# A change to a kernel

A Trainium2 kernel in raw Bass. Each change is traced through the code before it is run; then its result is given, and at the end why.

## The inputs

From the reference program:

~~~python
kernel_name = 'mk_seq_preln_d2_jaxref_r8_9f075a'
~~~

The reference program's inputs, by name, type and shape:

~~~text
L0_attn_x: float32 [1, 1024, 512]
L0_attn_Wqkv: float32 [512, 384]
L0_attn_bqkv: float32 [384]
L0_attn_Wo: float32 [128, 512]
L0_attn_bo: float32 [512]
L0_ffn_w1: float32 [1792, 512]
L0_ffn_mean_w1: float32 [1792, 512]
L0_ffn_w2: float32 [512, 1792]
L0_ffn_mean_w2: float32 [512, 1792]
L0_ffn_w3: float32 [1792, 512]
L0_ffn_mean_w3: float32 [1792, 512]
L1_attn_q_a_w: float32 [512, 192]
L1_attn_q_a_norm_w: float32 [192]
L1_attn_q_b_w: float32 [192, 6144]
L1_attn_kv_a_w: float32 [512, 128]
L1_attn_kv_a_norm_w: float32 [64]
L1_attn_kv_b_w: float32 [64, 8192]
L1_attn_o_w: float32 [4096, 512]
L1_attn_idx_wq_w: float32 [512, 2048]
L1_attn_idx_wk_w: float32 [512, 128]
L1_attn_idx_weights_w: float32 [512, 16]
L1_ffn_lora_A: float32 [8, 16, 512]
L1_ffn_lora_B: float32 [8, 512, 16]
L1_ffn_W: float32 [512, 512]
L1_ffn_bias: float32 [512]
L1_ffn_lora_weights: float32 [8]
~~~

## The kernel

This version passes the check below. Parts that the changes do not touch are left out, as marked.

~~~python
from contextlib import ExitStack
import numpy as np
import concourse.bass as bass
from concourse import mybir
F32 = mybir.dt.float32
F32R = mybir.dt.float32r
BF16 = mybir.dt.bfloat16
I8 = mybir.dt.int8
ALU = mybir.AluOpType
ACT = mybir.ActivationFunctionType
AXX = mybir.AxisListType.X
P = 128
S = 1024
HID = 512
NT = S // P
NK = HID // P
# ... lines 17 to 19 left out
HEADS, NOPE, ROPE, VD = 32, 128, 64, 128
QKD = NOPE + ROPE
QR, KR = 192, 64
IDXH, IDXD, TOPK = 16, 128, 128
PAIRS = HEADS // 2
LATW = QR + KR + ROPE + IDXH
LORA_N, LORA_R, LORA_SCALE = 8, 16, 2.0
EPS = 1e-5
BIG = 1.0e30
FUTURE = -3.0e38
TAKEN = -3.3e38
WCHUNKS = 2 * NI + 16
ROW_FREE = 9
RING = []
for _c in range(WCHUNKS):
    _slot = _c % 3 if _c < ROW_FREE else (_c - ROW_FREE) % 4
    _users = [_n for _n in range(_c) if RING[_n][0] == _slot]
    RING.append((_slot, _users[-1] if _users else None, len(_users)))
TRI = [P * (t * (t + 1) // 2) for t in range(NT + 1)]
# ... lines 39 to 45 stand in the diff
ATT_ORDER = [(_step[0], int(_step[1:])) for _step in
             "S0 S1 S2 T0 S3 T1 S4 T2 S5 T3 S6 O0 T4 Y0 Y1 S7 Y2 T5 Y3 T6 T7 O1 Y4 Y5 Y6 Y7".split()]
PE_ORDER = """T9 Q0+ S11 T10 V0 S12 T11 Q1+ T12 S13 T13 V1 T14 S14 T15 S15 T16 T17 V2 S0+ T18 T19 S1+ Q2+ T20 T21 S2+ S3+
# ... lines 49 to 53 left out
    S3+ T0+ V3 T1+ R2+ W1 S4+ S5+ T2+ S6+ T3+ S7+ T4+ R3+ T5+ T6+ S8+ T7+ S9+ T8+ S10+ T9+"""
POOL_ORDER = """S8 S9 G0+ S10 S11 S12 R0+ G1+ S13 S14 S15 R1+ S0+ S1+ W0 S2+ G2+ S3+ W1 G3+ S4+ S5+ R2+ S6+ R3+ S7+"""
def steps(order, period):
# ... lines 57 to 63 stand in the diff
LAST_BANKS = (0, 2, 4, 5)
GROUPS = []
for _i in range(16):
# ... lines 67 to 71 left out
def build(nc, x_in, wqkv, bqkv, wo, bo, w1, m1, w2, m2, w3, m3, qa, qan, qb, kva, kvan, kvb, ow,
# ... lines 73 to 75 left out
    with ctx:
        def sem(name):
            return ctx.enter_context(nc.semaphore(name))
        def sbin(scope, name, shape, dt=F32):
            return scope.enter_context(nc.sbuf_tensor(name, shape, dt))
# ... lines 81 to 98 left out
        ps = ctx.enter_context(nc.psum_tensor("ps", [P, 8, 512], F32))
# ... lines 100 to 134 left out
        latT_h = sbin(l_scope, "latT_h", [P, 3, S], F32R)
        latT_l = sbin(l_scope, "latT_l", [P, 2, S], F32R)
        v3 = sbin(l_scope, "v3", [P, NT, 3 * KR], F32R)
        mbias = sbin(l_scope, "mbias", [P, TRI[NT]], BF16)
        cosq = sbin(l_scope, "cosq", [P, S])
        sinq = sbin(l_scope, "sinq", [P, S])
        i_scope = ExitStack()
# ... lines 142 to 147 stand in the diff
        iwq_h = sbin(i_scope, "iwq_h", [P, 2, NK, IDXD], F32R)
        iwq_l = sbin(i_scope, "iwq_l", [P, 2, NK, IDXD], F32R)
        relu = sbin(i_scope, "relu", [P, 2, S])
        acc = sbin(i_scope, "acc", [P, TRI[NT] - P])
        top8 = sbin(i_scope, "top8", [P, 3, 8])
        t_scope = ExitStack()
        lat = sbin(t_scope, "lat", [P, NT, LATW])
        latn = sbin(t_scope, "latn", [P, NT, 384])
        lat_sq = sbin(t_scope, "lat_sq", [P, NT, QR])
        norm_bc = sbin(t_scope, "norm_bc", [P, QR + KR])
        cosk = sbin(t_scope, "cosk", [P, NT, ROPE // 2])
        sink = sbin(t_scope, "sink", [P, NT, ROPE // 2])
        rope_t = sbin(t_scope, "rope_t", [P, 2, NT, ROPE // 2])
# ... lines 161 to 170 left out
        pr_out = sbin(r_scope, "pr_out", [P, 2, 512 + HID])
# ... lines 172 to 174 left out
        lBT = sbin(r_scope, "lBT", [P, HID])
        lc_col = sbin(r_scope, "lc_col", [P, 1])
        lc2_col = sbin(r_scope, "lc2_col", [P, 1])
# ... lines 178 to 195 stand in the diff
        ol_f = sbin(h_scope, "ol_f", [P, 2, 512])
        ol_h = sbin(h_scope, "ol_h", [P, 2, S], F32R)
        ol_l = sbin(h_scope, "ol_l", [P, 2, S], F32R)
        wfin_h, wfin_l = (t[:].rearrange("p a s -> p (a s)").rearrange("p (k n) -> p k n", k=NK)
                          for t in (qc_h[0], qc_l[0]))
        h_scope.close()
        l_scope.close()
        def sems(prefix, names):
            return [sem(prefix + n) for n in names.split()]
        ld_x, ld_a, ld_l, ld_e = sems("ld_", "x a l e")
        ix_slot = sems("ix_", "ld0 ld1 ld2")
        ld_w, row_free = sems("ld_w", "0 1 2 3"), sem("row_free")
        consts, phase, st_out = sem("consts"), sem("phase"), sem("st_out")
        ln_xn, ln_tr, ln_hi, ln_lo = sems("ln_", "xn tr hi lo")
        rs_v, rs_s = sems("rs_", "v s")
        at_w, at_proj, at_q, at_qkv, at_v = sems("at_", "w proj q qkv v")
        at_s, at_max, at_exp, at_tr, at_hi, at_lo = sems("at_", "s max exp tr hi lo")
        at_o, at_ohi, at_ot, at_y, at_x = sems("at_", "o ohi ot y x")
        wt_d, wt_abs, wt_tot = sems("wt_", "d abs tot")
# ... lines 215 to 227 stand in the diff
        en_bias, en_y, en_o = sems("en_", "bias y o")
        block = ctx.enter_context(nc.Block())
        def reach(e, signal, count):
            if count > 0:
                e.wait_ge(signal, count)
        def meet(e, n):
            e.drain().then_inc(phase, 1)
            e.wait_ge(phase, 5 * n)
        def f(ap):
            return ap.bitcast(F32)
        def mm3(pe, dst, lh, ll, rh, rl, start, stop):
            pe.matmul(dst, lh, rl, start=start, stop=False)
            pe.matmul(dst, ll, rh, start=False, stop=False)
            return pe.matmul(dst, lh, rh, start=False, stop=stop)
# ... lines 242 to 247 left out
        def index_tiles(step):
            phase, head = divmod(step, IDXH)
# ... lines 250 to 258 left out
        def acc_of(t):
            return acc[:, TRI[t] - P:TRI[t + 1] - P]
# ... lines 261 to 266 left out
        def ring(chunk):
            slot, width = RING[chunk][0], wt_chunk(chunk)[2]
# ... lines 269 to 272 left out
        def _(sp):
# ... lines 274 to 283 left out
            for chunk in range(WCHUNKS):
# ... lines 285 to 287 left out
                slot = ring(chunk)
# ... lines 289 to 301 left out
                sp.dma_start(slot, ws).then_inc(ld_w[number], 16)
            meet(sp, 1)
            meet(sp, 2)
            for a, w, src in ((0, QR, qa), (QR, KR + ROPE, kva), (QR + KR + ROPE, IDXH, iww)):
                sp.dma_start(wlat_raw[:, :, a:a + w], src.rearrange("(k p) n -> p k n", p=P)).then_inc(lt_ld, 16)
            sp.dma_start(iwq_raw[:, 2], iwk.rearrange("(k p) n -> p k n", p=P)).then_inc(ik_ld, 16)
            def load_index(step):
                if step == 2:
                    sp.wait_ge(ik_w, 1)
                elif step > 2:
                    sp.wait_ge(ix_w, step - 2)
                sp.dma_start(iwq_raw[:, step % 3],
                             iwq.rearrange("(k p) n -> p k n", p=P)[:, :, ds(step % IDXH * IDXD, IDXD)])\
                    .then_inc(ix_slot[step % 3], 16)
            load_index(0)
            load_index(1)
            sp.dma_start(norm_bc[:, 0:QR], row(qan, QR)).then_inc(ld_l, 16)
            sp.dma_start(norm_bc[:, QR:QR + KR], row(kvan, KR)).then_inc(ld_l, 16)
            sp.dma_start(cosk[:], cos_k).then_inc(ld_l, 16)
            sp.dma_start(sink[:], sin_k).then_inc(ld_l, 16)
            sp.dma_start(cosq[:], cos_q).then_inc(ld_l, 16)
            sp.dma_start(sinq[:], sin_q).then_inc(ld_l, 16)
            def load_pair(j):
                reach(sp, pr_t, 2 * j)
                reach(sp, pr_pe, j)
                sp.dma_start(qb_raw[:, 0, :], qb[0:P, ds(j * 2 * QKD, 2 * QKD)]).then_inc(pr_ldq, 16)
                sp.dma_start(qb_raw[0:QR - P, 1, :], qb[P:QR, ds(j * 2 * QKD, 2 * QKD)]).then_inc(pr_ldq, 16)
                sp.dma_start(kvb_raw[:], kvb[:, ds(j * 512, 512)]).then_inc(pr_ldq, 16)
                reach(sp, pr_mm, j)
                sp.dma_start(ow_raw[:], ow[ds(j * 256, 256), :].rearrange("(a p) n -> p a n", p=P)).then_inc(pr_ldo, 16)
            def load_final():
                sp.dma_start(lA_sb[:], lA.rearrange("n r d -> (n r) d")).then_inc(en_ld, 16)
                for k in range(NK):
                    sp.dma_start(lB_sb[:, k, :].rearrange("p (n r) -> p n r", n=LORA_N),
                                 lB[:, tile(k), :].rearrange("n p r -> p n r")).then_inc(en_ld, 16)
                for n in range(LORA_N):
                    sp.dma_start(lc_col[n * LORA_R:(n + 1) * LORA_R, :], row(lcoef[n:n + 1], 1, LORA_R)).then_inc(en_ld, 16)
                sp.dma_start(lW_sb[:], lW.rearrange("(k p) n -> p k n", p=P)).then_inc(en_ld, 16)
            def store_pair(j):
                sp.wait_ge(pr_sp, j + 1)
                part = f(pr_hl[:])
                sp.dma_start(wq_d[:, 0:P, ds(j * 256, 256)].rearrange("m p n -> p m n"), part[:, :, 0:256])\
                    .then_inc(pr_st, 16)
                sp.dma_start(wq_d[:, P:QR, ds(j * 256, 256)].rearrange("m p n -> p m n"),
# ... lines 346 to 374 stand in the diff
                    sp.dma_start(f(dst[:, slot, 0, :]), wq_d[m, 0:P, cols]).then_inc(hd_ldq[slot], 16)
                    sp.dma_start(f(dst[0:KR, slot, 1, :]), wq_d[m, P:QR, cols]).then_inc(hd_ldq[slot], 16)
                sp.dma_start(f(wq_h[KR:P, slot, 1, :]), wq_d[0, P:QR, cols]).then_inc(hd_ldq[slot], 16)
# ... lines 378 to 386 stand in the diff
                    load_wq(pair + 1)
                if pair >= 2:
                    sp.wait_ge(hd_y, 4 * pair)
                load_wuvo(pair)
            sp.wait_ge(hd_s, 16 * (PAIRS - 1))
            for m, dst in enumerate((wfin_h, wfin_l)):
                sp.dma_start(f(dst).rearrange("p k n -> p (k n)"), wfin_d[m]).then_inc(ld_e, 16)
# ... lines 394 to 400 left out
        def _(pool):
# ... lines 402 to 407 left out
            for chunk in range(WCHUNKS):
                m, s, width = wt_chunk(chunk)
                slot = ring(chunk)
                pool.wait_ge(ld_w[RING[chunk][0]], 32 * (RING[chunk][2] + 1))
                pool.tensor_tensor(slot, slot, base[m][:, s * width:(s + 1) * width], ALU.subtract).then_inc(wt_d, 1)
# ... lines 413 to 417 left out
            pool.tensor_tensor(wlat_l[:], wlat_raw[:], f(wlat_h[:]), ALU.subtract).then_inc(lt_w, 1)
# ... lines 419 to 421 left out
            pool.tensor_tensor(iwq_l[:, 1], iwq_raw[:, 2], f(iwq_h[:, 1]), ALU.subtract).then_inc(ik_w, 1)
# ... lines 423 to 426 left out
            def index_weights_lo(step):
                pool.wait_ge(ix_wh, step + 1)
                pool.tensor_tensor(iwq_l[:, step % 2], iwq_raw[:, step % 3], f(iwq_h[:, step % 2]),
                                   ALU.subtract).then_inc(ix_w, 1)
            def drop_later(phase):
                pool.wait_ge(ix_acc, (48, 80, 112)[phase])
                for t in INDEX_TILES[phase]:
# ... lines 434 to 439 stand in the diff
                pool.tensor_tensor(pr_hl[:, 1, :], pr_out[:, j % 2, :], f(pr_hl[:, 0, :]), ALU.subtract)\
# ... lines 441 to 461 stand in the diff
                    if kind == "S":
                        w = (i % NT + 1) * P
                        pool.wait_ge(hd_rec, 8 * p + i // 2 + 1)
# ... lines 465 to 479 stand in the diff
                        pool.tensor_tensor(ol_l[:, p % 2, c], ol_f[:, i, :], f(ol_h[:, p % 2, c]), ALU.subtract)\
                            .then_inc(hd_olo, 1)
            for period in range(-1, PAIRS):
                head_period(period)
            meet(pool, 4)
            pool.wait_ge(ld_e, 48)
            for t in range(NT):
                pool.wait_ge(ln_xn, NT * 3 + t + 1)
                pool.tensor_tensor(xt(t), xt(t), row_bc[:], ALU.add).then_inc(en_bias, 1)
        @block.scalar
        def _(act):
            COPY = ACT.Copy
# ... lines 492 to 494 left out
            def norm_hi(l, after=None):
                for t in range(NT):
                    act.wait_ge(ln_tr, NT * l + t + 1)
                    act.activation(xn_h[:, :, tile(t)], ps[:, t % 2, :].rearrange("p (k s) -> p k s", k=NK),
                                   COPY).then_inc(ln_hi, 1)
# ... lines 500 to 502 left out
            def weight_chunk():
# ... lines 504 to 507 left out
                slot = ring(chunk)
# ... lines 509 to 524 left out
            for kind, i in ATT_ORDER:
# ... lines 526 to 532 left out
                elif kind == "T":
                    for c in range(2):
                        act.wait_ge(at_tr, 2 * i + c + 1)
                        act.activation(pTx_h[:, 4 * c:4 * c + 4, tile(i % 4)],
                                       ps[:, 4 + c, :].rearrange("p (k s) -> p k s", k=4), COPY).then_inc(at_hi, 1)
                    weight_chunk()
                elif kind == "O":
                    act.wait_ge(at_o, i + 1)
                    act.activation(oT[:, 0, :], ps[:, 6, :], COPY).then_inc(at_ohi, 1)
# ... lines 542 to 549 left out
            def weight_hi(g, par, k):
                act.wait_ge(ff_tr, 3 * g + k + 1)
                act.activation(wc_h[:, par, k, :], ps[:, 6 + (3 * par + k) % 2, :], COPY).then_inc(ff_hi, 1)
            for half in range(2):
                for k in range(3):
                    weight_hi(half * NI, 0, k)
                def step(s, par, last=False):
# ... lines 557 to 564 left out
                    act.activation(hT_h[:, par, :], hf[:], COPY).then_inc(ff_hhi, 1)
# ... lines 566 to 574 left out
            def lat_evict(t):
                act.wait_ge(lt_mm, t + 1)
                act.activation(lat[:, t, :], ps[:, 2 + t % 4, 0:LATW], COPY).then_inc(lt_ev, 1)
            for t in range(NT):
                act.wait_ge(ln_tr, NT * 2 + t + 1)
                act.activation(xn_h[:, :, tile(t)], ps[:, t % 2, :].rearrange("p (k s) -> p k s", k=NK),
                               COPY).then_inc(ln_hi, 1)
# ... lines 582 to 585 left out
            for b in range(2):
                act.wait_ge(ik_mm, b + 1)
                act.activation(ikT_h[:, b * 512:(b + 1) * 512], ps[:, b, :], COPY).then_inc(ik_hi, 1)
            def lat_hi(t):
                act.wait_ge(lt_tr, t + 1)
                act.activation(latT_h[:, :, tile(t)], ps[:, 6 + t % 2, 0:3 * P].rearrange("p (k s) -> p k s", k=3),
                               COPY).then_inc(lt_hi, 1)
# ... lines 593 to 598 stand in the diff
                if step == 1:
                    act.wait_ge(ik_mm, 2)
                reach(act, ix_q, step - 1)
                act.activation(iwq_h[:, step % 2], iwq_raw[:, step % 3], COPY).then_inc(ix_wh, 1)
# ... lines 603 to 608 left out
            def pair_transposed(j):
                act.wait_ge(pr_t, 2 * j + 1)
                act.activation(kvbT[:].rearrange("p a n -> p (a n)"), ps[:, 6, 0:4 * KR], COPY).then_inc(pr_tev, 1)
                act.wait_ge(pr_t, 2 * j + 2)
                act.activation(qbT[:].rearrange("p a n -> p (a n)"), ps[:, 7, 0:2 * QR], COPY).then_inc(pr_tev, 1)
                reach(act, pr_sp, j - 1)
                for k, parts in ((0, P), (1, QR - P)):
                    rot = qb_raw[0:parts, k, :].rearrange("p (h r) -> p h r", h=2)[:, :, NOPE:QKD]\
# ... lines 617 to 619 left out
            def pair_evict(j):
                act.wait_ge(pr_mm, j + 1)
                for k, parts in ((0, P), (1, QR - P)):
                    src = ps[0:parts, 6, 256 + P * k:256 + P * k + P]
# ... lines 624 to 630 left out
                act.activation(pr_hl[:, 0, :], pr_out[:, j % 2, :], COPY).then_inc(pr_ev, 1)
# ... lines 632 to 635 left out
            for step in range(STEPS):
                if step + 1 < STEPS:
                    index_hi(step + 1)
                if step + 3 < STEPS:
                    index_weights_hi(step + 3)
# ... lines 641 to 647 stand in the diff
                if step == 3:
                    sqrt(3, 16)
                if step in PAIR_AT:
                    pair_evict(PAIR_AT[step])
            for j in range(11, PAIRS):
# ... lines 653 to 659 left out
            for k in range(NK):
                act.wait_ge(en_mm, k + 1)
                if k:
                    act.wait_ge(en_lo, k)
# ... lines 664 to 669 stand in the diff
                    if kind == "S":
                        w = (i % NT + 1) * P
                        act.wait_ge(hd_max, 16 * p + i + 1)
                        act.activation(pm[:, i % 4, 0:w], pm[:, i % 4, 0:w], ACT.Exp, bias=smx[:, i:i + 1],
                                       scale=-1.0, accum_out=smx[:, 16 + i:17 + i]).then_inc(hd_exp, 1)
                    elif kind == "T":
# ... lines 676 to 678 left out
                        act.activation(dst[:, 4 * c:4 * c + nk, tile(tq % 4)],
                                       ps[:, 4 + i % 2, 0:nk * P].rearrange("p (k s) -> p k s", k=nk),
                                       COPY).then_inc(hd_hi, 1)
                    elif kind == "V":
                        h, b = divmod(i, 2)
                        mine, other = slice(KR * h, KR * h + KR), slice(KR * (1 - h), KR * (1 - h) + KR)
                        act.wait_ge(hd_o, 4 * p + i + 1)
                        reach(act, hd_olo, 2 * (p - 1) + b + 1)
                        act.activation(ol_f[mine, b, :], ps[other, 6, :], COPY).then_inc(hd_ocp, 1)
                    elif kind == "W":
                        act.wait_ge(hd_of, 4 * p + i + 3)
# ... lines 690 to 699 stand in the diff
            sqrt(4, NT)
            norm_hi(3)
        @block.vector
        def _(dve):
# ... lines 704 to 737 left out
            def norm_lo(l, t):
                dve.wait_ge(ln_hi, NT * l + t + 1)
                dve.tensor_tensor(xn_l[:, :, tile(t)], ps[:, t % 2, :].rearrange("p (k s) -> p k s", k=NK),
                                  f(xn_h[:, :, tile(t)]), ALU.subtract).then_inc(ln_lo, 1)
            def norm_scale(l, t):
                if t >= 2:
                    dve.wait_ge(ln_tr, NT * l + t - 1)
                dve.tensor_scalar(xn_t[:, t % 2, :], xt(t), mv[:, t, 0:1], rs_out[:, t:t + 1],
                                  ALU.subtract, ALU.mult).then_inc(ln_xn, 1)
# ... lines 747 to 777 left out
            for kind, i in ATT_ORDER:
# ... lines 779 to 790 left out
                elif kind == "O":
                    dve.wait_ge(at_ohi, i + 1)
                    dve.tensor_tensor(oT[:, 1, :], ps[:, 6, :], f(oT[:, 0, :]), ALU.subtract).then_inc(at_ot, 1)
                    dve.reciprocal(sm0[:, 3 * NT + 4 * i:3 * NT + 4 * i + 4], sm0[:, 2 * NT + 4 * i:2 * NT + 4 * i + 4])
                    dve.drain()
                else:
                    dve.wait_ge(at_y, i + 1)
                    dve.scalar_tensor_tensor(xt(i), ps[:, 7 - i % 2, :], sm0[:, 3 * NT + i:3 * NT + i + 1], xt(i),
                                             ALU.mult, ALU.add).then_inc(at_x, 1)
# ... lines 800 to 807 left out
            def effective(s, k):
# ... lines 809 to 815 left out
                dve.scalar_tensor_tensor(dst, sg, coef[:, k:k + 1], bs, ALU.mult, ALU.add).then_inc(ff_we, 1)
            def weight_lo(g, par, k):
                dve.wait_ge(ff_hi, 3 * g + k + 1)
                dve.tensor_tensor(wc_l[:, par, k, :], ps[:, 6 + (3 * par + k) % 2, :], f(wc_h[:, par, k, :]),
                                  ALU.subtract).then_inc(ff_lo, 1)
            for half in range(2):
# ... lines 822 to 826 left out
                def step(s, par, ahead=True, last=False):
# ... lines 828 to 834 left out
                    dve.tensor_tensor(hf[:], ps[:, 5, :], silu[:], ALU.mult).then_inc(ff_mul, 1)
                    dve.drain()
                    dve.wait_ge(ff_hhi, g + 1)
                    dve.tensor_tensor(hT_l[:, par, :], hf[:], f(hT_h[:, par, :]), ALU.subtract).then_inc(ff_h, 1)
# ... lines 839 to 850 left out
                for i in range(4):
                    xs = x[:, ds((half * 4 + i) * HID, HID)]
                    dve.wait_ge(ff_y, 4 * half + i + 1)
                    dve.tensor_tensor(xs, xs, ps[:, i, :], ALU.add).then_inc(ff_x, 1)
# ... lines 855 to 860 left out
            for b in range(2):
                c = slice(512 * b, 512 * b + 512)
                dve.wait_ge(ik_hi, b + 1)
                dve.tensor_tensor(ikT_l[:, c], ps[:, b, :], f(ikT_h[:, c]), ALU.subtract).then_inc(ik_lo, 1)
            dve.wait_ge(lt_ev, NT)
            dve.tensor_scalar(iw[:], lat[:, :, QR + KR + ROPE:LATW], float(IDXH) ** -0.5 * float(IDXD) ** -0.5, None,
                              ALU.mult)
# ... lines 868 to 874 stand in the diff
            def lat_means(c, w):
                dve.tensor_reduce(rs_var[:, NT * c:NT * c + NT], lat_sq[:, :, 0:w], AXX, ALU.add)
                dve.drain()
                dve.tensor_scalar(rs_var[:, NT * c:NT * c + NT], rs_var[:, NT * c:NT * c + NT], 1.0 / w, EPS,
                                  ALU.mult, ALU.add)
            def lat_scale(t):
                dve.scalar_tensor_tensor(latn[:, t, 0:QR], lat[:, t, 0:QR], rs_out[:, t:t + 1], norm_bc[:, 0:QR],
                                         ALU.mult, ALU.mult)
                dve.scalar_tensor_tensor(lv[:, t], lat[:, t, QR:QR + KR].rearrange("p (a c) -> p a c", a=2),
# ... lines 884 to 896 stand in the diff
                elif step == 1:
                    lat_means(0, QR)
                elif step == 2:
                    lat_squares(QR, KR)
                    lat_means(1, KR)
                    dve.drain().then_inc(rs_v, 1)
                elif step == 4:
                    newton(3, 16)
                    dve.wait_ge(ld_l, 16 * 6)
                elif step in (5, 6):
# ... lines 907 to 921 stand in the diff
                    dve.wait_ge(lt_hi, t + 1)
                    dve.tensor_tensor(latT_l[:, :, tile(t)],
                                      src[:, 0:3 * P].rearrange("p (k s) -> p k s", k=3)[:, 0:3:2, :],
# ... lines 925 to 935 stand in the diff
                    w = iw[:, t, head:head + 1]
                    dve.wait_ge(ix_r, n + 1)
                    if head == 0:
                        dve.tensor_scalar(acc_of(t), relu_slot(n, (t + 1) * P), w, None, ALU.mult).then_inc(ix_acc, 1)
                    else:
                        dve.wait_ge(ix_acc, n - len(tiles) + 1)
                        dve.scalar_tensor_tensor(acc_of(t), relu_slot(n, (t + 1) * P), w, acc_of(t), ALU.mult, ALU.add)\
                            .then_inc(ix_acc, 1)
            def topk_round(step):
                tiles = index_tiles(step)
# ... lines 946 to 974 stand in the diff
                if last:
                    dve.drain()
                    dve.bn_stats(stats[:, 6 * i:6 * i + 6], xt(i))
            def head_period(period):
                for kind, i, p in steps(DVE_ORDER, period):
                    if kind == "S":
# ... lines 981 to 984 left out
                        dve.tensor_tensor_reduce(out=pm[:, i % 4, 0:w], in0=two_banks(2 * (i % 2), w),
                                                 in1=mbias[:, TRI[t]:TRI[t + 1]], scale=1.0, scalar=3.0 * BIG,
                                                 op0=ALU.add, op1=ALU.min, accum_out=smx[:, i:i + 1])\
                            .then_inc(hd_max, 1)
# ... lines 989 to 991 left out
                    elif kind == "T":
# ... lines 993 to 996 left out
                        dve.tensor_tensor(dl[at], ps[:, 4 + i % 2, 0:nk * P].rearrange("p (k s) -> p k s", k=nk),
                                          f(dh[at]), ALU.subtract).then_inc(hd_lo, 1)
                    elif kind == "V":
                        h, b = divmod(i, 2)
                        r = slice(KR * h, KR * h + KR)
# ... lines 1002 to 1014 stand in the diff
            for period in range(-1, PAIRS):
                head_period(period)
            for i in range(4):
                dve.wait_ge(hd_y, 4 * PAIRS + i + 1)
# ... lines 1019 to 1022 left out
            for t in range(NT + 2):
# ... lines 1024 to 1027 left out
                if t >= 2:
                    dve.wait_ge(en_bias, t - 1)
                    dve.wait_ge(en_y, t - 1)
                    dve.tensor_tensor(xt(t - 2), xt(t - 2), ps[:, 2 + (t + 1) % 2, :], ALU.add).then_inc(en_o, 1)
        @block.tensor
        def _(pe):
# ... lines 1034 to 1165 left out
            def index_project(step):
# ... lines 1167 to 1170 left out
                else:
                    pe.wait_ge(ix_qlo, step - 1)
                for k in range(NK):
                    last = mm3(pe, ps[:, par, 0:c.stop - c.start], iwq_h[:, par, k, :], iwq_l[:, par, k, :],
                               xn_h[:, k, c], xn_l[:, k, c], k == 0, k == NK - 1)
# ... lines 1176 to 1181 stand in the diff
                for k in range(3):
                    last = pe.transpose(ps[:, 6 + t % 2, tile(k)], latn[:, t, tile(k)], ident[:])
                last.then_inc(lt_tr, 1)
            def index_scores(step):
                par, first = step % 2, INDEX_COLS[step // IDXH][0]
                pe.wait_ge(ix_qlo, step + 1)
# ... lines 1188 to 1222 left out
            for step in range(STEPS):
                if step + 1 < STEPS:
                    index_project(step + 1)
# ... lines 1226 to 1232 stand in the diff
                if step in PAIR_AT:
                    pair_products(PAIR_AT[step])
            for j in range(11, PAIRS):
# ... lines 1236 to 1238 left out
            pe.wait_ge(ix_qlo, STEPS)
# ... lines 1240 to 1242 left out
            pe.wait_ge(ix_r, 7 * IDXH)
            pe.wait_ge(en_bt, 1)
            for k in range(NK):
                for c in range(NK):
# ... lines 1247 to 1252 stand in the diff
                    one = mm3(pe, ps[:, bank, :], ol_h[:, q % 2, tile(i)], ol_l[:, q % 2, tile(i)],
                              wuvo_h[:, q % 2, :], wuvo_l[:, q % 2, :], q == p - 1 or first or last, q == p)
                one.then_inc(hd_y, 1)
            def head_period(period):
                for kind, i, p in steps(PE_ORDER, period):
                    if kind == "S":
                        h, t = divmod(i, NT)
                        w = (t + 1) * P
                        if t % 4 == 0:
                            pe.wait_ge(hd_qlo, 4 * p + i // 4 + 1)
# ... lines 1263 to 1280 left out
                    elif kind == "V":
# ... lines 1282 to 1294 left out
                        for k in range(nk):
                            q = slice(max(0, k - 4 * b) * P, 512)
                            v = v3[:, k, h * KR:h * KR + P]
                            pe.matmul(ps[:, 6, q], v, pl[:, k, q], start=k == 0, stop=False)
# ... lines 1299 to 1321 stand in the diff
                        pe.wait_ge(hd_ldu[p % 2], 32 * (p // 2) + 32)
                        if i == 0:
                            if p + 1 < PAIRS:
                                reach(pe, hd_rc, 4 * (p + 1) + 3)
# ... lines 1326 to 1336 left out
            pe.wait_ge(hd_olo, 2 * PAIRS)
# ... lines 1338 to 1383 left out
~~~

## The check

Each version is built for the chip and then run in the instruction-level simulator with its race detector on. The run must end, and the outputs must be finite and agree with the reference within bounds. A version can fail by a data race, a semaphore race, a deadlock, NaN or inf, wrong values, a read of memory that it has not written, or a refusal by the build. The simulator fills memory that was never written with NaN and refuses most reads of bytes that still belong to an earlier tile.

## Change 1, to the kernel above

~~~diff
--- before.py
+++ after.py
@@ -39,7 +39,7 @@
 INDEX_TILES = ((1, 2, 3), (4, 5), (6, 7))
 INDEX_COLS = ((P, 512), (512, 768), (768, 1024))
 STEPS = 3 * IDXH
-PAIR_AT = {20: 0, 23: 1, 26: 2, 29: 3, 32: 4, 34: 5, 37: 6, 39: 7, 42: 8, 44: 9, 47: 10}
+PAIR_AT = {22: 0, 24: 1, 27: 2, 29: 3, 32: 4, 34: 5, 37: 6, 39: 7, 42: 8, 44: 9, 47: 10}
 LAT_AT = 9
 def ds(start, size):
     return bass.ds(start, size)
@@ -57,7 +57,7 @@
     for step in order.split():
         ahead = step.endswith("+")
         pair = period + ahead
-        if 0 <= pair < PAIRS:
+        if 0 <= pair < PAIRS and (pair or step[0] not in "QGR"):
             yield step[0], int(step[1:-1] if ahead else step[1:]), pair
 Q_BANKS = (7, 7, 7, 3)
 Y_BANKS = (7, 6, 3, 6)
@@ -142,6 +142,7 @@
         iw = sbin(i_scope, "iw", [P, NT, IDXH])
         ikT_h = sbin(i_scope, "ikT_h", [P, S], F32R)
         ikT_l = sbin(i_scope, "ikT_l", [P, S], F32R)
+        iq_f = sbin(i_scope, "iq_f", [P, 2, 384])
         iqT_h = sbin(i_scope, "iqT_h", [P, 2, 384], F32R)
         iqT_l = sbin(i_scope, "iqT_l", [P, 2, 384], F32R)
         iwq_raw = sbin(i_scope, "iwq_raw", [P, 3, NK, IDXD])
@@ -178,18 +179,20 @@
         lW_sb = sbin(r_scope, "lW_sb", [P, NK, HID])
         wf = sbin(r_scope, "wf", [P, HID])
         wf_h = sbin(r_scope, "wf_h", [P, NK, HID], F32R)
-        wf_l = relu[:].rearrange("p a s -> p (a s)").rearrange("p (k n) -> p k n", k=NK).bitcast(F32R)
+        wf_l = pr_out[:].rearrange("p a s -> p (a s)").rearrange("p (k n) -> p k n", k=NK).bitcast(F32R)
         r_scope.close()
         i_scope.close()
         h_scope = ExitStack()
         wq_h = sbin(h_scope, "wq_h", [P, 2, 2, 256], F32R)
         wq_l = sbin(h_scope, "wq_l", [P, 2, 2, 256], F32R)
+        rop = sbin(h_scope, "rop", [P, 2, 2, 512])
+        qc_h0 = sbin(h_scope, "qc_h0", [P, 2, S], F32R)
+        qc_l0 = sbin(h_scope, "qc_l0", [P, 2, S], F32R)
         wuvo_h = sbin(h_scope, "wuvo_h", [P, 2, HID], F32R)
         wuvo_l = sbin(h_scope, "wuvo_l", [P, 2, HID], F32R)
-        rop = sbin(h_scope, "rop", [P, 2, 2, 512])
-        qc_h = [sbin(h_scope, f"qc_h{m}", [P, 2, S], F32R) for m in range(2)]
-        qc_l = [sbin(h_scope, f"qc_l{m}", [P, 2, S], F32R) for m in range(2)]
         pm = sbin(h_scope, "pm", [P, 4, S])
+        qc_h = [qc_h0, sbin(h_scope, "qc_h1", [P, 2, S], F32R)]
+        qc_l = [qc_l0, sbin(h_scope, "qc_l1", [P, 2, S], F32R)]
         smx = sbin(h_scope, "smx", [P, 48])
         pTa_h = sbin(h_scope, "pTa_h", [P, 4, 512], F32R)
         pTa_l = sbin(h_scope, "pTa_l", [P, 4, 512], F32R)
@@ -215,13 +218,14 @@
         ff_we, ff_tr, ff_hi, ff_lo = sems("ff_", "we tr hi lo")
         ff_gate, ff_up, ff_silu, ff_mul, ff_hhi, ff_h, ff_y, ff_x = sems("ff_", "gate up silu mul hhi h y x")
         lt_ld, lt_w, lt_mm, lt_ev, lt_norm, lt_tr, lt_hi, lt_lo = sems("lt_", "ld w mm ev norm tr hi lo")
+        lt_rot, lt_v = sems("lt_", "rot v")
         ik_ld, ik_w, ik_mm, ik_hi, ik_lo = sems("ik_", "ld w mm hi lo")
         ix_wh, ix_w, ix_q, ix_qhi, ix_qlo, ix_s, ix_r, ix_acc, ix_mask = sems("ix_", "wh w q qhi qlo s r acc mask")
-        tk_max, tk_rep = sems("tk_", "max rep")
+        tk_max, tk_rep, tk_mask = sems("tk_", "max rep mask")
         pr_ldq, pr_ldo, pr_t, pr_tev, pr_mm, pr_ev, pr_z, pr_sp, pr_st = sems("pr_", "ldq ldo t tev mm ev z sp st")
         pr_pe = sem("pr_pe")
         hd_ldq, hd_ldu = sems("hd_ldq", "0 1"), sems("hd_ldu", "0 1")
-        hd_q, hd_rc, hd_rot, hd_qhi, hd_qlo = sems("hd_", "q rc rot qhi qlo")
+        hd_wz, hd_q, hd_rc, hd_rot, hd_qhi, hd_qlo = sems("hd_", "wz q rc rot qhi qlo")
         hd_s, hd_max, hd_exp, hd_rec, hd_p, hd_tr, hd_hi, hd_lo = sems("hd_", "s max exp rec p tr hi lo")
         hd_o, hd_ocp, hd_of, hd_ohi, hd_olo, hd_y, hd_x = sems("hd_", "o ocp of ohi olo y x")
         en_ld, en_tb, en_bt, en_mm, en_f, en_hi, en_lo, en_st = sems("en_", "ld tb bt mm f hi lo st")
@@ -346,29 +350,6 @@
                              part[0:QR - P, :, 256:512]).then_inc(pr_st, 16)
                 sp.dma_start(wuvo_d[:, ds(j * P, P), :].rearrange("m p n -> p m n"), part[:, :, 512:1024])\
                     .then_inc(pr_st, 16)
-            for step in range(2, STEPS):
-                load_index(step)
-                if step == 20:
-                    sp.wait_ge(lt_lo, NT)
-                    load_pair(0)
-                    load_final()
-                if step - 4 in PAIR_AT:
-                    load_pair(PAIR_AT[step - 4] + 1)
-                if step - 6 in PAIR_AT:
-                    store_pair(PAIR_AT[step - 6])
-            store_pair(8)
-            load_pair(10)
-            store_pair(9)
-            for j in range(10, PAIRS):
-                if j + 1 < PAIRS:
-                    load_pair(j + 1)
-                store_pair(j)
-            sp.wait_ge(pr_st, 48 * PAIRS)
-            sp.wait_ge(en_lo, NK)
-            for m, src in enumerate((wf_h, wf_l)):
-                sp.dma_start(wfin_d[m], f(src[:]).rearrange("p k n -> p (k n)")).then_inc(en_st, 16)
-            sp.wait_ge(en_st, 32)
-            meet(sp, 3)
             def load_wq(pair):
                 cols, slot = ds(pair * 256, 256), pair % 2
                 for m, dst in enumerate((wq_h, wq_l)):
@@ -378,9 +359,36 @@
             def load_wuvo(pair):
                 for m, dst in enumerate((wuvo_h, wuvo_l)):
                     sp.dma_start(f(dst[:, pair % 2, :]), wuvo_d[m, ds(pair * P, P), :]).then_inc(hd_ldu[pair % 2], 16)
-            load_wq(0)
-            load_wq(1)
+            for step in range(2, STEPS):
+                load_index(step)
+                if step == 20:
+                    sp.wait_ge(lt_lo, NT)
+                    load_pair(0)
+                if step - 4 in PAIR_AT:
+                    load_pair(PAIR_AT[step - 4] + 1)
+                if step - 6 in PAIR_AT:
+                    store_pair(PAIR_AT[step - 6])
+            store_pair(8)
+            load_pair(10)
+            load_final()
+            store_pair(9)
+            for j in range(10, PAIRS):
+                if j + 1 < PAIRS:
+                    load_pair(j + 1)
+                store_pair(j)
+                if j == 12:
+                    sp.wait_ge(pr_st, 48 * 13)
+                    sp.wait_ge(ix_acc, 7 * IDXH)
+                    load_wq(0)
+                    load_wq(1)
+            sp.wait_ge(pr_st, 48 * PAIRS)
+            sp.wait_ge(tk_mask, 5)
             load_wuvo(0)
+            sp.wait_ge(en_lo, NK)
+            for m, src in enumerate((wf_h, wf_l)):
+                sp.dma_start(wfin_d[m], f(src[:]).rearrange("p k n -> p (k n)")).then_inc(en_st, 16)
+            sp.wait_ge(en_st, 32)
+            meet(sp, 3)
             for pair in range(1, PAIRS):
                 if pair + 1 < PAIRS:
                     sp.wait_ge(hd_q, 4 * pair)
@@ -434,6 +442,33 @@
                     d = acc[:, TRI[t] - P + t * P:TRI[t] + t * P]
                     pool.affine_select(out=d, in_=d, compare_op=ALU.is_ge, fill=FUTURE, base=0,
                                        pattern=[[-1, P]], channel_multiplier=1).then_inc(ix_mask, 1)
+            def index_lo(step):
+                lo, hi = INDEX_COLS[step // IDXH]
+                pool.wait_ge(ix_qhi, step + 1)
+                pool.tensor_tensor(iqT_l[:, step % 2, 0:hi - lo], iq_f[:, step % 2, 0:hi - lo],
+                                   f(iqT_h[:, step % 2, 0:hi - lo]), ALU.subtract).then_inc(ix_qlo, 1)
+            def lat_rotate(o):
+                kp = lat[:, :, QR + KR:QR + KR + ROPE].rearrange("p t (i two) -> p t i two", two=2)
+                kt = latn[:, :, 256:384].rearrange("p t (a b c) -> p t a b c", a=2, b=2)
+                pool.tensor_tensor(rope_t[:, 0], kp[:, :, :, o], cosk[:], ALU.mult)
+                pool.tensor_tensor(rope_t[:, 1], kp[:, :, :, 1 - o], sink[:], ALU.mult)
+                pool.drain()
+                pool.tensor_tensor(kt[:, :, o, 0, :], rope_t[:, 0], rope_t[:, 1], ALU.add if o else ALU.subtract)\
+                    .then_inc(lt_rot, 1)
+                pool.drain()
+            def lat_values():
+                lv = latn[:, :, 256:384].rearrange("p t (a b c) -> p t a b c", a=2, b=2)[:, :, :, 1, :]
+                vt = v3[:].rearrange("p t (m a c) -> p t m a c", m=3, a=2)
+                pool.wait_ge(lt_norm, 1)
+                pool.tensor_copy(vt[:, :, 0], lv)
+                pool.tensor_copy(vt[:, :, 2], lv)
+                pool.drain()
+                pool.tensor_tensor(vt[:, :, 1], lv, f(vt[:, :, 0]), ALU.subtract).then_inc(lt_v, 1)
+            def topk_mask(phase):
+                for k, t in enumerate(INDEX_TILES[phase]):
+                    pool.wait_ge(tk_rep, (45, 78)[phase] + k + 1)
+                    pool.tensor_scalar(mbias[:, TRI[t]:TRI[t + 1]], acc_of(t), TAKEN, BIG, ALU.is_gt, ALU.mult)\
+                        .then_inc(tk_mask, 1)
             def split_pair(j):
                 pool.wait_ge(pr_ev, j + 1)
                 reach(pool, pr_st, 48 * j)
@@ -441,21 +476,52 @@
                     .then_inc(pr_sp, 1)
             for step in range(3):
                 index_weights_lo(step)
+            index_lo(0)
             for step in range(STEPS):
+                if step + 1 < STEPS:
+                    index_lo(step + 1)
                 if step + 3 < STEPS:
                     index_weights_lo(step + 3)
-                if step % IDXH == IDXH - 1:
-                    drop_later(step // IDXH)
-                if step == 17:
+                if step in (IDXH, 2 * IDXH):
+                    drop_later(step // IDXH - 1)
+                if step == 1:
+                    pool.wait_ge(lt_ev, NT)
+                    pool.wait_ge(ld_l, 16 * 6)
+                    lat_rotate(0)
+                elif step == 3:
+                    lat_rotate(1)
+                elif step == 10:
+                    lat_values()
+                elif step == 18:
                     pool.wait_ge(lt_lo, NT)
                     pool.memset(pr_out[:], 0.0).then_inc(pr_z, 1)
+                elif step == 33:
+                    topk_mask(0)
                 if step in PAIR_AT:
                     split_pair(PAIR_AT[step])
+            drop_later(2)
+            topk_mask(1)
+            pool.wait_ge(tk_mask, 5)
+            pool.memset(f(wq_l[KR:P, :, 1, :]), 0.0).then_inc(hd_wz, 1)
+            pool.wait_ge(hd_wz, 1)
             for j in range(11, PAIRS):
                 split_pair(j)
             for k in range(NK):
                 pool.wait_ge(en_hi, k + 1)
                 pool.tensor_tensor(wf_l[:, k, :], wf[:], f(wf_h[:, k, :]), ALU.subtract).then_inc(en_lo, 1)
+            def rotate_add(p, i):
+                pool.wait_ge(hd_rc, 4 * p + i + 1)
+                pool.tensor_tensor(rop[:, i % 2, 0, :], rop[:, i % 2, 0, :], rop[:, i % 2, 1, :], ALU.add)\
+                    .then_inc(hd_rot, 1)
+            def rotate_lo(p, i):
+                h, n = divmod(i, 2)
+                c = slice(512 * n, 512 * n + 512)
+                pool.wait_ge(hd_qhi, 4 * p + i + 1)
+                pool.tensor_tensor(qc_l[p % 2][:, h, c], rop[:, i % 2, 0, :], f(qc_h[p % 2][:, h, c]),
+                                   ALU.subtract).then_inc(hd_qlo, 1)
+            for i in range(4):
+                rotate_add(0, i)
+                rotate_lo(0, i)
             meet(pool, 3)
             def head_period(period):
                 for kind, i, p in steps(POOL_ORDER, period):
@@ -465,15 +531,9 @@
                         pool.tensor_scalar(pm[:, i % 4, 0:w], pm[:, i % 4, 0:w], smx[:, 32 + i:33 + i], 0.0,
                                            ALU.mult, ALU.add).then_inc(hd_p, 1)
                     elif kind == "G":
-                        pool.wait_ge(hd_rc, 4 * p + i + 1)
-                        pool.tensor_tensor(rop[:, i % 2, 0, :], rop[:, i % 2, 0, :], rop[:, i % 2, 1, :], ALU.add)\
-                            .then_inc(hd_rot, 1)
+                        rotate_add(p, i)
                     elif kind == "R":
-                        h, n = divmod(i, 2)
-                        c = slice(512 * n, 512 * n + 512)
-                        pool.wait_ge(hd_qhi, 4 * p + i + 1)
-                        pool.tensor_tensor(qc_l[p % 2][:, h, c], rop[:, i % 2, 0, :], f(qc_h[p % 2][:, h, c]),
-                                           ALU.subtract).then_inc(hd_qlo, 1)
+                        rotate_lo(p, i)
                     else:
                         c = slice(512 * i, 512 * i + 512)
                         pool.wait_ge(hd_ohi, 2 * p + i + 1)
@@ -593,6 +653,7 @@
             def index_hi(step):
                 lo, hi = INDEX_COLS[step // IDXH]
                 act.wait_ge(ix_q, step + 1)
+                act.activation(iq_f[:, step % 2, 0:hi - lo], ps[:, step % 2, 0:hi - lo], COPY)
                 act.activation(iqT_h[:, step % 2, 0:hi - lo], ps[:, step % 2, 0:hi - lo], COPY).then_inc(ix_qhi, 1)
             def index_weights_hi(step):
                 act.wait_ge(ix_slot[step % 3], 16 * (step // 3 + 1))
@@ -641,7 +702,7 @@
                 if LAT_AT <= step < LAT_AT + NT:
                     lat_hi(step - LAT_AT)
                 if step in PAIR_AT:
-                    if step == 20:
+                    if step == 22:
                         act.wait_ge(pr_z, 1)
                     pair_transposed(PAIR_AT[step])
                 index_relu(step)
@@ -664,6 +725,13 @@
                 act.activation(wf[:], ps[:, 2 + k, :], COPY).then_inc(en_f, 1)
                 act.wait_ge(en_f, k + 1)
                 act.activation(wf_h[:, k, :], wf[:], COPY).then_inc(en_hi, 1)
+            def rotate_hi(p, i):
+                h, n = divmod(i, 2)
+                act.wait_ge(hd_rot, 4 * p + i + 1)
+                act.activation(qc_h[p % 2][:, h, 512 * n:512 * n + 512], rop[:, i % 2, 0, :],
+                               COPY).then_inc(hd_qhi, 1)
+            for i in range(4):
+                rotate_hi(0, i)
             meet(act, 3)
             def head_period(period):
                 for kind, i, p in steps(ACT_ORDER, period):
@@ -690,10 +758,7 @@
                         reach(act, hd_y, 4 * p)
                         act.activation(ol_h[:, p % 2, 512 * i:512 * i + 512], ol_f[:, i, :], COPY).then_inc(hd_ohi, 1)
                     else:
-                        h, n = divmod(i, 2)
-                        act.wait_ge(hd_rot, 4 * p + i + 1)
-                        act.activation(qc_h[p % 2][:, h, 512 * n:512 * n + 512], rop[:, i % 2, 0, :],
-                                       COPY).then_inc(hd_qhi, 1)
+                        rotate_hi(p, i)
             for period in range(-1, PAIRS):
                 head_period(period)
             meet(act, 4)
@@ -868,7 +933,6 @@
             dve.drain()
             kt = latn[:, :, 256:384].rearrange("p t (a b c) -> p t a b c", a=2, b=2)
             lv = kt[:, :, :, 1, :]
-            vt = v3[:].rearrange("p t (m a c) -> p t m a c", m=3, a=2)
             def lat_squares(a, w):
                 dve.tensor_tensor(lat_sq[:, :, 0:w], lat[:, :, a:a + w], lat[:, :, a:a + w], ALU.mult)
                 dve.drain()
@@ -884,13 +948,6 @@
                                          rs_out[:, NT + t:NT + t + 1],
                                          norm_bc[:, QR:QR + KR].rearrange("p (a c) -> p a c", a=2),
                                          ALU.mult, ALU.mult)
-            def lat_rotate(o):
-                kp = lat[:, :, QR + KR:QR + KR + ROPE].rearrange("p t (i two) -> p t i two", two=2)
-                dve.tensor_tensor(rope_t[:, 0], kp[:, :, :, o], cosk[:], ALU.mult)
-                dve.tensor_tensor(rope_t[:, 1], kp[:, :, :, 1 - o], sink[:], ALU.mult)
-                dve.drain()
-                dve.tensor_tensor(kt[:, :, o, 0, :], rope_t[:, 0], rope_t[:, 1], ALU.add if o else ALU.subtract)
-                dve.drain()
             def lat_work(step):
                 if step == 0:
                     lat_squares(0, QR)
@@ -907,15 +964,8 @@
                     for t in range(4 * (step - 5), 4 * (step - 5) + 4):
                         lat_scale(t)
                 elif step == 7:
-                    lat_rotate(0)
-                    lat_rotate(1)
-                elif step == 8:
-                    dve.tensor_copy(latn[:, :, QR:256], latn[:, :, P:QR])
-                    dve.drain().then_inc(lt_norm, 1)
-                    dve.tensor_copy(vt[:, :, 0], lv)
-                    dve.tensor_copy(vt[:, :, 2], lv)
                     dve.drain()
-                    dve.tensor_tensor(vt[:, :, 1], lv, f(vt[:, :, 0]), ALU.subtract)
+                    dve.tensor_copy(latn[:, :, QR:256], latn[:, :, P:QR]).then_inc(lt_norm, 1)
                 elif LAT_AT <= step < LAT_AT + NT:
                     t = step - LAT_AT
                     src = ps[:, 6 + t % 2, :]
@@ -925,11 +975,6 @@
                                       f(latT_h[:, 0:3:2, tile(t)]), ALU.subtract)
                     dve.tensor_tensor(latT_h[KR:P, 1, tile(t)], src[KR:P, P:2 * P],
                                       f(latT_h[KR:P, 1, tile(t)]), ALU.subtract).then_inc(lt_lo, 1)
-            def index_lo(step):
-                lo, hi = INDEX_COLS[step // IDXH]
-                dve.wait_ge(ix_qhi, step + 1)
-                dve.tensor_tensor(iqT_l[:, step % 2, 0:hi - lo], ps[:, step % 2, 0:hi - lo],
-                                  f(iqT_h[:, step % 2, 0:hi - lo]), ALU.subtract).then_inc(ix_qlo, 1)
             def index_sum(step):
                 head, tiles = step % IDXH, index_tiles(step)
                 for n, t in tiles:
@@ -946,29 +991,34 @@
                 for k, (n, t) in enumerate(tiles):
                     if step % IDXH == 0:
                         dve.wait_ge(ix_mask, t + 1)
+                        reach(dve, tk_rep, (0, 48, 80)[step // IDXH])
                     else:
                         dve.wait_ge(tk_rep, n - len(tiles) + 1)
                     dve.max(top8[:, k, :], acc_of(t)).then_inc(tk_max, 1)
                 for k, (n, t) in enumerate(tiles):
                     dve.wait_ge(tk_max, n + 1)
                     dve.match_replace(acc_of(t), top8[:, k, :], acc_of(t), TAKEN).then_inc(tk_rep, 1)
-            def topk_mask(phase):
-                for k, t in enumerate(INDEX_TILES[phase]):
-                    dve.wait_ge(tk_rep, (45, 78, 110)[phase] + k + 1)
-                    dve.tensor_scalar(mbias[:, TRI[t]:TRI[t + 1]], acc_of(t), TAKEN, BIG, ALU.not_equal, ALU.mult)
-            index_lo(0)
+            def rotate(p, i):
+                c, bank = slice(512 * (i % 2), 512 * (i % 2) + 512), Q_BANKS[i]
+                lo, hi = slice(0, KR), slice(KR, P)
+                dve.wait_ge(hd_q, 4 * p + i + 1)
+                reach(dve, hd_qlo, 4 * p + i - 1)
+                dve.tensor_tensor(rop[:, i % 2, 0, :], ps[:, bank, :], cosq[:, c], ALU.mult)
+                dve.tensor_tensor(rop[lo, i % 2, 1, :], ps[hi, bank, :], sinq[hi, c], ALU.mult)
+                dve.tensor_tensor(rop[hi, i % 2, 1, :], ps[lo, bank, :], sinq[lo, c], ALU.mult).then_inc(hd_rc, 1)
             for step in range(STEPS):
-                if step + 1 < STEPS:
-                    index_lo(step + 1)
                 index_sum(step)
                 lat_work(step)
                 if step >= IDXH:
                     topk_round(step - IDXH)
-                if step in (31, 47):
-                    topk_mask(step // IDXH - 1)
             for step in range(2 * IDXH, STEPS):
                 topk_round(step)
-            topk_mask(2)
+                if step >= STEPS - 4:
+                    rotate(0, step - STEPS + 4)
+            for k, t in enumerate(INDEX_TILES[2]):
+                dve.wait_ge(tk_rep, 110 + k + 1)
+                dve.tensor_scalar(mbias[:, TRI[t]:TRI[t + 1]], acc_of(t), TAKEN, BIG, ALU.not_equal, ALU.mult)
+            dve.wait_ge(tk_mask, 5)
             meet(dve, 3)
             def output_add(i, bank, last):
                 dve.tensor_tensor(xt(i), xt(i), ps[:, bank, :], ALU.add).then_inc(hd_x, 1)
@@ -1002,13 +1052,7 @@
                         dve.wait_ge(hd_ocp, 4 * p + i + 1)
                         dve.tensor_tensor(ol_f[r, b, :], ps[r, 6, :], ol_f[r, b, :], ALU.add).then_inc(hd_of, 1)
                     elif kind == "Q":
-                        c, bank = slice(512 * (i % 2), 512 * (i % 2) + 512), Q_BANKS[i]
-                        lo, hi = slice(0, KR), slice(KR, P)
-                        dve.wait_ge(hd_q, 4 * p + i + 1)
-                        reach(dve, hd_qlo, 4 * p + i - 1)
-                        dve.tensor_tensor(rop[:, i % 2, 0, :], ps[:, bank, :], cosq[:, c], ALU.mult)
-                        dve.tensor_tensor(rop[lo, i % 2, 1, :], ps[hi, bank, :], sinq[hi, c], ALU.mult)
-                        dve.tensor_tensor(rop[hi, i % 2, 1, :], ps[lo, bank, :], sinq[lo, c], ALU.mult).then_inc(hd_rc, 1)
+                        rotate(p, i)
                     else:
                         dve.wait_ge(hd_y, 4 * p + i + 1)
                         output_add(4 * (1 - p % 2) + i, Y_BANKS[i], p == PAIRS - 1)
@@ -1176,6 +1220,7 @@
                 last.then_inc(ix_q, 1)
             def lat_transposes(t):
                 if t == 0:
+                    pe.wait_ge(lt_rot, 2)
                     pe.wait_ge(lt_norm, 1)
                 else:
                     reach(pe, lt_lo, t - 1)
@@ -1226,7 +1271,7 @@
                 if LAT_AT <= step < LAT_AT + NT:
                     lat_transposes(step - LAT_AT)
                 if step in PAIR_AT:
-                    if step == 20:
+                    if step == 22:
                         pe.wait_ge(lt_lo, NT)
                     pair_transposes(PAIR_AT[step])
                 index_scores(step)
@@ -1247,6 +1292,29 @@
                     pe.matmul(ps[:, 2 + k, tile(c)], lA_sb[:, tile(k)], lBT[:, tile(c)], start=True, stop=False)
                     last = pe.matmul(ps[:, 2 + k, tile(c)], lW_sb[:, c, tile(k)], ident[:], start=False, stop=True)
                 last.then_inc(en_mm, 1)
+            def queries(p, i):
+                h, n = divmod(i, 2)
+                pe.wait_ge(hd_ldq[p % 2], 80 * (p // 2) + 80)
+                if i == 0:
+                    reach(pe, hd_x, 4 * (p - 2) + 1)
+                elif i == 1:
+                    reach(pe, hd_rc, 4 * p + 1)
+                elif i == 2:
+                    reach(pe, hd_rc, 4 * p + 2)
+                elif i == 3:
+                    reach(pe, hd_max, 16 * (p - 1) + 16)
+                w, c, bank = slice(h * P, h * P + P), slice(512 * n, 512 * n + 512), Q_BANKS[i]
+                slot = p % 2
+                mm3(pe, ps[:, bank, :], wq_h[:, slot, 0, w], wq_l[:, slot, 0, w],
+                    latT_h[:, 0, c], latT_l[:, 0, c], True, False)
+                pe.matmul(ps[:, bank, :], wq_l[:, slot, 1, w], latT_h[:, 1, c], start=False, stop=False)
+                pe.matmul(ps[:, bank, :], wq_h[:, slot, 1, w], latT_h[:, 1, c], start=False, stop=True)\
+                    .then_inc(hd_q, 1)
+            pe.wait_ge(hd_wz, 1)
+            pe.wait_ge(pr_ev, PAIRS)
+            pe.wait_ge(en_f, NK)
+            for i in range(4):
+                queries(0, i)
             meet(pe, 3)
             def output(i, p, bank, first, last):
                 for q in ((p - 1, p) if not first and not last else (p,)):
@@ -1299,23 +1367,7 @@
                             done = pe.matmul(ps[:, 6, q], v, ph[:, k, q], start=False, stop=k == nk - 1)
                         done.then_inc(hd_o, 1)
                     elif kind == "Q":
-                        h, n = divmod(i, 2)
-                        pe.wait_ge(hd_ldq[p % 2], 80 * (p // 2) + 80)
-                        if i == 0:
-                            reach(pe, hd_x, 4 * (p - 2) + 1)
-                        elif i == 1:
-                            reach(pe, hd_rc, 4 * p + 1)
-                        elif i == 2:
-                            reach(pe, hd_rc, 4 * p + 2)
-                        elif i == 3:
-                            reach(pe, hd_max, 16 * (p - 1) + 16)
-                        w, c, bank = slice(h * P, h * P + P), slice(512 * n, 512 * n + 512), Q_BANKS[i]
-                        slot = p % 2
-                        mm3(pe, ps[:, bank, :], wq_h[:, slot, 0, w], wq_l[:, slot, 0, w],
-                            latT_h[:, 0, c], latT_l[:, 0, c], True, False)
-                        pe.matmul(ps[:, bank, :], wq_l[0:KR, slot, 1, w], latT_h[0:KR, 1, c], start=False, stop=False)
-                        pe.matmul(ps[:, bank, :], wq_h[:, slot, 1, w], latT_h[:, 1, c], start=False, stop=True)\
-                            .then_inc(hd_q, 1)
+                        queries(p, i)
                     elif kind == "Y":
                         half = 1 - p % 2
                         pe.wait_ge(hd_olo, 2 * p + half + 1)
~~~

### Trace

1. Hunks in order.
 - `PAIR_AT`: first three entries become 22, 24, 27.
 - `steps`: drops Q, G and R steps for pair 0.
 - New buffer `iq_f` [P,2,384] F32 in `i_scope`.
 - `wf_l` moves from `relu` to `pr_out`; `h_scope` buffers are reordered.
 - New semaphores `lt_rot`, `lt_v`, `tk_mask`, `hd_wz`.
 - SP: `load_final` later; `load_wq(0)`, `load_wq(1)`, `load_wuvo(0)` before `meet(sp, 3)`.
 - Pool gains `index_lo`, `lat_rotate`, `lat_values`, `topk_mask(0/1)`, a `wq_l` memset, `pr_out` as `wf_l`, and pair 0's rotation. `drop_later` moves one step.
 - ACT: `iq_f` copy, `rotate_hi` before the barrier.
 - DVE: loses the moved work, gains `rotate(0, i)` among the last top-k rounds.
 - PE: `lt_rot` wait, `queries(0, i)` before the barrier, and a 128-row `wq_l` operand.

2. Memory overlay. `h_scope` starts where `i_scope` started. Old offsets in bytes: `iw` 0–512, `ikT_h` –4608, `ikT_l` –8704, `iq_f` –11776, `iqT_h` –14848, `iqT_l` –17920, `iwq_raw` –24064, `iwq_h` –28160, `iwq_l` –32256, `relu` –40448, `acc` –58368, `top8` –58464. New: `wq_h` 0–4096, `wq_l` –8192, `rop` –16384, `qc_h0` –24576, `qc_l0` –32768, `wuvo_h` –36864, `wuvo_l` –40960, `pm` –57344. Everything used before barrier 3 ends below 40960, under any `r_scope` buffer above `i_scope`. Each early writer must follow the last reader below it.

3. Are `load_wq(0)` and `load_wq(1)` too early over `iw` and `ikT`? SP first does `sp.wait_ge(ix_acc, 7 * IDXH)`, which is 112 = 48+32+32, every `index_sum`. That DVE work waited on `ix_r`, hence on the score matmuls that read `ikT`. The DRAM source is `wq_d` columns of pairs 0 and 1; `pr_st` at 48·13 = 624 equals all stores issued so far (0..12), so no later store can fill the count.

4. The `wq_l` memset covers partitions 64–127, both slots. `drop_later(2)` on the same queue waited for `ix_acc` 112, so `ikT_l` is dead. The DMA into that half-plane goes to `dst[0:KR, slot, 1, :]`, partitions 0–63, so bytes are disjoint. Later pairs keep writing only 0–63, so the zeros persist, and the full-height `wq_l[:, slot, 1, w]` product adds zero times finite `latT_h`. PE waits `hd_wz` before the first use.

5. `rop` (DVE) overlays `ikT_l`'s tail, `iq_f`, `iqT_h` and part of `iqT_l`. DVE waits `hd_q`; PE issued that after `hd_wz`, which pool increments after `index_lo(47)`; PE's own score reads come before. `qc_h0` (ACT) follows `hd_rot` from pool, past `index_weights_lo(47)`. `qc_l0` (pool) takes 512 bytes of `relu`, dead at `ix_acc` 112. `load_wuvo(0)` writes only slot 0: 32768–34816 and 36864–38912, all `relu`, and `wf_l` no longer lives there. Slot 1, which reaches `acc`, is loaded after the barrier.

6. `wf_l` in `pr_out`: 2·1024 = 4·512 elements, shape agrees. Pool writes it after `split_pair(15)`, which waited `pr_ev` 16 and is pool's own last read; stores read `pr_hl`.

7. `index_lo` on pool. GpSimd may not touch PSUM, as the Trainium skill's PSUM page states; the operand is now `iq_f`, in SBUF. ACT writes `iq_f` one instruction before the one carrying `ix_qhi`; the same page makes ScalarE's queue strict FIFO, and the kernel already relies on this form in `rop` with one `hd_rc`. Reuse: `index_hi(s+2)` needs project(s+2), which waited `ix_qlo` ≥ s+1, meaning `index_lo(s)` finished. For s=0: project(2) waits 1. For the last, project(47) waits 46. `iqT_l` slot reuse follows PE's `index_scores(s)` before project(s+2).

8. Did `ix_qlo` formerly stand in for DVE's `ik_lo`? `ikT_l` still has to precede scores. Projects 0 and 1 overwrite banks 0 and 1 that `ik_lo` reads, before scores(0); their waits for those steps are in left-out lines 1167–1170, so only that need shows.

9. Lat work. Pool waits `lt_ev` and `ld_l` 96 at step 1; writes `kt[:, :, o, 0, :]` while DVE writes `kt[..., 1, :]`, disjoint runs of 32. Drains separate `rope_t` writes and reads. `lt_rot` reaches 2 at pool step 3, PE waits 2 at step 9. `lt_norm` follows DVE's drain; pool step 10 reads `lv`. Could `load_pair(0)` overwrite `latn` under pool? `load_index(20)` waits `ix_w` 18, from pool step 14, after `lat_values`. Nobody visible waits `lt_v`, but `v3` is read after barrier 3, and `meet` drains.

10. Pair timing. Pair 1 at step 24: `load_pair(1)` sits at SP step 26, whose `load_index(26)` needs `ix_w` 24, pool step 20; then it waits for pair 0 at PE step 22. SP step 28 runs `load_pair(2)` (needs `pr_mm` 2, PE step 24), then `store_pair(0)`. Pool at step 24 blocks in `split_pair(1)` for `pr_st` 48. Does PE step 24 need pool beyond that? Scores(24) want `ix_qlo` 25, done at pool step 23; project(25) wants 24; ACT's `index_weights_hi(27)` has its load, issued earlier. No cycle. Later entries 44 and 47 are unchanged; `load_final` now follows `load_pair(10)`, and its printed consumers come after the step loop.

11. Top-k. `topk_mask(0)` waits `tk_rep` 46–48, reached at DVE step 31; `topk_mask(1)` 79–80, reached at step 47; `tk_mask` totals 5. DVE's added waits 48 and 80 equal finished phases. `is_gt` TAKEN: FUTURE −3.0e38 exceeds −3.3e38, and taken entries equal TAKEN, so it agrees with `not_equal`. `drop_later(0)` at pool step 16 needs `ix_acc` 48 from DVE step 15, while DVE's wait for the mask ends step 16: no ring.

12. Pair 0's rotation chain. PE waits `pr_ev` 16 and `en_f` 4, freeing bank 3 (ACT's `wf` reads banks 2–5); query 0 goes to bank 7, query 1 waits `hd_rc` 1, query 2 waits 2, query 3 takes bank 3. DVE's query 2 waits `hd_qlo` 1; pool alternates add and lo, ACT supplies `hd_qhi`. ACT and pool reach this after the `en_hi`/`en_lo` loop, which needs no DVE top-k. `hd_q` is 4 after it, so after the barrier `load_wq(2)` into slot 0 passes properly. The `steps` filter removes exactly these Q, G, R steps.

13. Space: `iq_f` adds 3072 bytes below `t_scope` and `r_scope`; the total cannot be formed from the printed lines. Names `queries`, `rotate`, `load_wq` are defined before use.

14. Nothing traced leads to a failure. The riskiest access is the pre-barrier write of `h_scope` buffers over live index buffers, closed by `sp.wait_ge(ix_acc, 7 * IDXH)` and the `hd_wz` chain. Residual risk lies in unseen lines and the space total. The forecast is that the version passes.

Verdict before the run: it passes the check (chance of passing: 82 in 100).

### Result

The version passed the check. It also gave the right result on a Trainium2 chip.

## Why change 1 passed

A near version failed with a data race:

~~~text
RaceCondition: Serialization hazard (Pool instruction with Q7 core 4 writing SBUF partitions 64-79 then Pool instruction with Q7 core 0 writing SBUF partitions 64-79): the earlier instruction is Pool instruction #187 and engine Pool is only synchronized with Pool instructions through #182 when the current instruction issues; two Q7 cores both reading, or both writing, the same 16 SBUF partitions at the same time can corrupt data and hang the Pool engine (seen on trn2 hardware). Make the Pool engine wait for the earlier instruction's completion before it issues the current one.
Earlier instruction:
[cut]
~~~

From that version to this one:

~~~diff
--- before.py
+++ after.py
@@ -502,5 +502,7 @@
             drop_later(2)
             topk_mask(1)
+            pool.wait_ge(tk_mask, 5)
             pool.memset(f(wq_l[KR:P, :, 1, :]), 0.0).then_inc(hd_wz, 1)
+            pool.wait_ge(hd_wz, 1)
             for j in range(11, PAIRS):
                 split_pair(j)
~~~

The easiest place to break is `pool.memset(f(wq_l[KR:P, :, 1, :]), 0.0)`. It starts at partition 64, and the cores of a Pool compute instruction are counted from the operand's start partition, so core 0 writes partitions 64-79. The `topk_mask` instructions before it start at partition 0, so there core 4 has those partitions.

The message states the deciding rule: two Q7 cores must not both read or both write the same 16 partitions at once, whatever the bytes. The Trainium skill's GPSIMD page adds that consecutive Pool instructions are no barrier between cores.

`pool.wait_ge(tk_mask, 5)` closes it: 3 masks plus 2 make 5, so every `topk_mask` write is complete. The near version lacks that wait. Its message has core 4 writing 64-79, then core 0, with Pool synchronized only through #182 and #187 outstanding. The later instruction is the memset, the only printed Pool instruction that starts at partition 64. #187 is likely a `topk_mask` write; the printed text is cut before it names the two.

`pool.wait_ge(hd_wz, 1)` guards the reverse order, memset then `split_pair(11)`, whose waits on `pr_ev` and `pr_st` do not follow the memset's completion in the printed code. That line removed alone is not run.

The trace in hindsight. The forecast was right, but the trace missed the decisive risk. Step 4 tested the memset for dead bytes and persistence of the zeros, and step 14 cited the `hd_wz` chain only for overlay order; neither asked which Q7 cores share partitions 64-79, and neither quoted the two Pool waits around the memset. Step 11's "`tk_mask` totals 5" is right, but was not tied to the memset.

Step 12's "needs no DVE top-k" is too wide: pool reaches the `en_lo` loop only after `topk_mask(1)`, which waits `tk_rep` 80 from DVE step 47; only the last phase's rounds are not needed, and that is enough to avoid a ring.

Step 8 rested on left-out lines, and step 13 left the space total open; the result settles both for this version. The near run shows that the hazard in step 4's instruction was real.

To carry over. When a Pool instruction starting at a nonzero partition is placed among Pool instructions starting at partition 0, work out which Q7 core has each 16 partitions in both, and look for a Pool wait on completion or an explicit Pool drain on each side.
